# Graph attention layer, then a modulated attention and gated MLP block

A Trainium2 kernel in raw Bass, and a series of changes to it. Each change is traced through the code, then its result is given.

The kernel takes 64 graphs of 64 nodes in 16 groups of four and carries each group through a masked graph attention, a normalised and modulated self-attention, and a gated MLP with a residual in `X`. SP issues the DMAs, PE does the products and transposes, VectorE the maxima, normalisation and some evacuations, ACT the exponentials and biased copies, and Pool splits values into a high and a low part so that a product is the sum of three terms. Each engine has its own written-out instruction stream, with the stages of neighbouring groups interleaved. Buffers such as `h`, `k1`, `Kd1` and `Vd1` come in pairs chosen by `g % 2`, and the eight banks of `PS` are reused by hand. Counting semaphores alone order the engines and the DMAs.

## The inputs

The reference program's inputs, by name, type and shape:

~~~text
x: float32 [64, 64, 256]
cond_1024: float32 [64, 256]
mask_BxSxSx11_ik0: int32 [64, 64, 64, 11]
L0_cond_W_self: float32 [256, 512]
L0_cond_b_self: float32 [256]
L0_cond_w_bias: float32 [11]
L0_cond_b_bias: float32 []
L0_cond_Wq: float32 [2, 256, 256]
L0_cond_bq: float32 [2, 256]
L0_cond_Wk: float32 [2, 256, 256]
L0_cond_bk: float32 [2, 256]
L0_cond_Wout: float32 [2, 16, 16, 256]
L0_cond_bout: float32 [2, 256]
L1_cond_Wqkv: float32 [256, 768]
L1_cond_bqkv: float32 [768]
L1_cond_Wproj: float32 [256, 256]
L1_cond_bproj: float32 [256]
L1_cond_W1: float32 [256, 1024]
L1_cond_b1: float32 [1024]
L1_cond_W2: float32 [1024, 256]
L1_cond_b2: float32 [256]
L1_cond_Wt: float32 [256, 1536]
L1_cond_bt: float32 [1536]
L1_cond_g1: float32 [256]
L1_cond_be1: float32 [256]
L1_cond_g2: float32 [256]
L1_cond_be2: float32 [256]
~~~

## The kernel

This version passes the check below. Parts that the changes do not touch are left out, as marked.

~~~python
from contextlib import ExitStack
import numpy as np
import concourse.bass as bass
import concourse.mybir as mybir
F32 = mybir.dt.float32
F32R = mybir.dt.float32r
I32 = mybir.dt.int32
ALU = mybir.AluOpType
ACT = mybir.ActivationFunctionType
AX = mybir.AxisListType
NB = 64
N = 64
T = NB * N
M = 20
L = 11
GB = 4
GT = GB * N
NG = NB // GB
NT = 2 * NG
NEG = -9000000000000000.0
EPS = 1e-05
VEC = {}
# ... lines 23 to 27 left out
NV = _at
ROWS = ("bself", "bo0", "bo1", "btg1", "bproj", "btg2", "b2")
HP = 32
VE = 4 * 17
TERMS = ((0, 0), (0, 1), (1, 0))
def build(nc, xT, x, adj, condT, wSx_in, wSq_in, wL0, wT, wA, wM1, wM2, vecs, rows, ident_in, out):
    def dram(name, shape):
        t = nc.dram_tensor(name, shape, F32)
# ... lines 36 to 39 left out
    with ctx:
        def sem(name):
            return ctx.enter_context(nc.semaphore(name))
        def sems(name, n):
            return [sem(f"{name}{i}") for i in range(n)]
        PS = ctx.enter_context(nc.psum_tensor("PS", [128, 8, 512], F32))
        def sb(name, shape, dt=F32, on=ctx):
            return on.enter_context(nc.sbuf_tensor(name, shape, dt))
# ... lines 48 to 52 left out
        X = sb("X", [128, NT, 256])
# ... lines 54 to 118 left out
        wm1 = wms[:, 0:2048].rearrange("p (j n) -> p j n", j=2)
        wm2 = wms[:, 2048:4096].rearrange("p (j n) -> p j n", j=8)
        Xw = X[:, :, :].rearrange("p t f -> p (t f)")
        wt = Xw[:, 5120:8192].rearrange("p (j n) -> p j n", j=2)
        wSq = Xw[:, 4608:5120].rearrange("p (j n) -> p j n", j=2)
        cT = Xw[:, 4352:4480].rearrange("p (j b) -> p j b", j=2)
# ... lines 125 to 128 left out
        TP = Xw[:, 1536:2048].rearrange("p (c b) -> p c b", c=8)
        boT = Xw[:, 1024:1536]
        qbs = Xw[:, 0:1024].rearrange("p (g i f) -> p g i f", g=2, i=2)
        d_c, d_sq, d_sx, d_vec, d_gk, d_gv, d_gq, d_id, d_t, d_rows, d_qbm, d_gm, d_out = (
            sem(n) for n in ("d_c", "d_sq", "d_sx", "d_vec", "d_gk", "d_gv", "d_gq", "d_id", "d_t", "d_rows",
                             "d_qbm", "d_gm", "d_out"))
        d_ad = sem("d_ad")
        d_q, d_m1, d_m2 = (sems(n, 4) for n in ("d_q", "d_m1", "d_m2"))
        d_qb = sem("d_qb")
        d_x, d_xt, d_kd0, d_kd1, d_gt, d_gtm = (
            sems(n, k) for n, k in (("d_x", 3), ("d_xt", 2), ("d_kd0", 2), ("d_kd1", 2),
                                    ("d_gt", 2), ("d_gtm", 2)))
        s_qbm, s_qd, s_mod, s_gatem, s_self, s_tsf, s_K, s_V, s_Q, s_S, s_T, s_O = (
            sem(n) for n in ("s_qbm", "s_qd", "s_mod", "s_gatem", "s_self", "s_tsf", "s_K", "s_V", "s_Q", "s_S", "s_T", "s_O"))
        s_th, s_K1, s_Q1, s_V1, s_S1, s_T1, s_O1, s_R1, s_pj, s_m1, s_m2 = (
            sem(n) for n in ("s_th", "s_K1", "s_Q1", "s_V1", "s_S1", "s_T1", "s_O1", "s_R1", "s_pj", "s_m1", "s_m2"))
        s_warm, s_setup, s_wql, s_bo, s_si, s_silu, s_tp, s_ab, s_gs, s_qs = (
            sem(n) for n in ("s_warm", "s_setup", "s_wql", "s_bo", "s_si", "s_silu", "s_tp", "s_ab", "s_gs", "s_qs"))
        s_nz, s_sf, s_l2, s_l3, s_l4, s_bias, s_sb, s_mx, s_kr, s_rec, s_o, s_x1 = (
            sem(n) for n in ("s_nz", "s_sf", "s_l2", "s_l3", "s_l4", "s_bias", "s_sb", "s_mx", "s_kr", "s_rec", "s_o",
                             "s_x1"))
        s_bs, s_ba, s_be, s_xn, s_k1, s_m1x, s_d1, s_rc1, s_o1, s_y, s_gh, s_gl, s_y2 = (
            sem(n) for n in ("s_bs", "s_ba", "s_be", "s_xn", "s_k1", "s_m1x", "s_d1", "s_rc1", "s_o1", "s_y", "s_gh",
                             "s_gl", "s_y2"))
        s_ce, s_q4, s_wqh, s_adf, s_sfT, s_v0, s_q0, s_p, s_pt, s_wah, s_w1h, s_w2h = (
            sem(n) for n in ("s_ce", "s_q4", "s_wqh", "s_adf", "s_sfT", "s_v0", "s_q0", "s_p", "s_pt", "s_wah", "s_w1h", "s_w2h"))
        s_v1d = sem("s_v1d")
        s_hf, s_q1, s_v1, s_e1, s_pt1, s_ot, s_g = (
            sem(n) for n in ("s_hf", "s_q1", "s_v1", "s_e1", "s_pt1", "s_ot", "s_g"))
        s_half, s_sfh, s_sfl, s_zk, s_zv, s_vo, s_zk1, s_zv1, s_vo1, s_l1, s_sub, s_oa, s_us, s_u, s_wal, s_w1l, s_w2l = (
            sem(n) for n in ("s_half", "s_sfh", "s_sfl", "s_zk", "s_zv", "s_vo", "s_zk1", "s_zv1", "s_vo1", "s_l1", "s_sub", "s_oa", "s_us",
                             "s_u", "s_wal", "s_w1l", "s_w2l"))
        s_pw, s_hh, s_hl, s_xb, s_x2, s_oh, s_ol, s_xb2, s_x3 = (
            sem(n) for n in ("s_pw", "s_hh", "s_hl", "s_xb", "s_x2", "s_oh", "s_ol", "s_xb2", "s_x3"))
        def v(name, c=0, w=1):
            a = VEC[name][0] + c
            return vec[:, a:a + w]
# ... lines 166 to 172 left out
        def values_bank(g):
            return 2 if g == NG - 1 else 3
        def outputs_bank(g, i, r):
            return 2 * r if g == NG - 1 and i else 4 + 2 * i + r
        def turned_outputs_bank(g):
            return 2 if g == NG - 2 else 1
        def projection_bank(g):
            return 3 if g in (NG - 4, NG - 3) else 0
        def bank(g, q):
            return (q if q < 2 else 2 + q) if g == 0 else 4 + (q + 2) % 4
        @block.sync
        def _(e):
            def load_x(g):
                e.dma_start(xs[g % 3][:, :, :], xTv[:, :, g * GT:(g + 1) * GT]).then_inc(d_x[g % 3], 16)
            def load_adj(g):
                e.dma_start(ad[:, :, :], adjv[:, 2 * g:2 * g + 2, :]).then_inc(d_ad, 16)
            def load_query(g):
                q4 = qb_mem[g * GB:(g + 1) * GB, :].rearrange("(i b) f -> b i f", b=2)
                for b in range(2):
                    e.dma_start(qbt[64 * b:64 * b + 64, :, :], q4[b].unsqueeze(0).to_broadcast([64, 2, 256])
                                ).then_inc(d_qb, 16)
            def load_gate(g):
                q4 = gate_mem[g * GB:(g + 1) * GB, 0:512].rearrange("(i b) f -> b i f", b=2)
                for b in range(2):
                    e.dma_start(gt[g % 2][64 * b:64 * b + 64, :, :], q4[b].unsqueeze(0).to_broadcast([64, 2, 512])
                                ).then_inc(d_gt[g % 2], 16)
            def load_gate_mlp(g):
                q4 = gate_mem[g * GB:(g + 1) * GB, 512:1024].rearrange("(i b) f -> b i f", b=2)
                for b in range(2):
                    e.dma_start(gtm[g % 2][64 * b:64 * b + 64, :, :], q4[b].unsqueeze(0).to_broadcast([64, 2, 512])
                                ).then_inc(d_gtm[g % 2], 16)
# ... lines 204 to 240 left out
                    if k == 0:
                        e.wait_ge(s_wql, 1)
                    e.dma_start(wAs[:, :, k * 256:(k + 1) * 256], wA[:, :, k * 256:(k + 1) * 256]).then_inc(d_q[k], 16)
                if s == 3:
                    e.wait_ge(s_gs, 2)
                    e.dma_start(gate_mem, gS).then_inc(d_gm, 16)
                if s == 5:
                    e.wait_ge(d_gm, 16)
            def scatter(g):
                e.wait_ge(s_k1, g + 1)
                if g == 0:
                    e.wait_ge(s_zk1, 2)
                if g >= 2:
                    e.wait_ge(s_S1, 2 * (g - 1))
                for k in range(8):
                    e.dma_start(Kd1[g % 2][16 * k:16 * k + 16, :, :, 64 * (k % 2):64 * (k % 2) + 64].rearrange(
                        "p c b k -> p (c b) k"), k1[g % 2][16 * k:16 * k + 16, :, :].rearrange(
                            "p c (b k) -> p (c b) k", k=N)).then_inc(d_kd1[g % 2], 16)
            def att(s):
                if s < NG:
                    scatter(s)
                if s == 2:
                    e.wait_ge(s_x1, NT)
                    load_gate(0)
                    load_gate(1)
                if 3 <= s < 7:
                    k = s - 3
                    e.dma_start(wm1[:, :, k * 256:(k + 1) * 256], wM1[:, :, k * 256:(k + 1) * 256]).then_inc(d_m1[k], 16)
                if 8 <= s < 12:
                    k = s - 8
                    e.dma_start(wm2[:, 2 * k:2 * k + 2, :], wM2[:, 2 * k:2 * k + 2, :]).then_inc(d_m2[k], 16)
                if 5 <= s <= NG + 2:
                    e.wait_ge(s_x2, s - 4)
                    load_gate(s - 3)
                if s == 12:
                    load_gate_mlp(0)
                    load_gate_mlp(1)
            def mlp(s):
                if s <= NG:
                    e.wait_ge(s_x3, 2 * (s - 2))
                    load_gate_mlp(s - 1)
                store(s - 2)
            e.dma_start(cT, condT.rearrange("(c p) b -> p c b", p=128)).then_inc(d_c, 16)
            e.dma_start(wSq, wSq_in).then_inc(d_sq, 16)
            load_x(0)
            e.dma_start(wSx[:, :, :], wSx_in).then_inc(d_sx, 16)
            e.dma_start(vec[:, :], vecs).then_inc(d_vec, 16)
            e.dma_start(ident[:, :], ident_in).then_inc(d_id, 16)
            load_x(1)
            e.dma_start(wG[:, :, 0:512], wL0[:, :, 512:1024]).then_inc(d_gk, 16)
            e.dma_start(wG[:, :, 512:1024], wL0[:, :, 1024:1536]).then_inc(d_gv, 16)
            e.dma_start(wqs, wL0[:, :, 0:512]).then_inc(d_gq, 16)
            load_adj(0)
            load_x(2)
            e.dma_start(wt, wT).then_inc(d_t, 16)
            e.wait_ge(s_qs, 1)
            e.dma_start(qb_mem, qS).then_inc(d_qbm, 16)
            e.dma_start(rowB, rows[3:7, :].rearrange("k f -> (k f)").unsqueeze(0).to_broadcast([64, 1024])
                        ).then_inc(d_rows, 16)
            e.dma_start(boB[:, :], rows[0, :].unsqueeze(0).to_broadcast([128, 256])).then_inc(d_rows, 16)
            e.dma_start(boT, rows[1:3, :].rearrange("k f -> (k f)").unsqueeze(0).to_broadcast([128, 512])
                        ).then_inc(d_rows, 16)
            e.wait_ge(d_qbm, 16)
            load_query(2)
            for s in range(NG + 2):
                gat(s)
            scatter(0)
            for s in range(1, NG + 3):
                att(s)
            for g in range(2):
                e.wait_ge(s_x3, 2 * g + 2)
                load_gate_mlp(g + 2)
                store(g)
            store(2)
            for s in range(5, NG + 2):
                mlp(s)
            e.wait_ge(d_out, 16 * NT)
        @block.tensor
        def _(e):
# ... lines 320 to 327 left out
            def features(g, i):
# ... lines 329 to 332 left out
                if g == 1:
                    e.wait_ge(s_sf, i + 1)
                elif g:
                    e.wait_ge(s_q0, 2 * (g - 2) + i + 1)
                for j in range(2):
# ... lines 338 to 425 left out
            def weights_turned(g, i):
                e.wait_ge(s_p, 2 * g + i + 1)
                if i:
                    e.wait_ge(s_pt, 4 * g + 2)
                elif g:
                    e.wait_ge(s_o, 2 * g)
                p = t0[i][:, :, :, :].rearrange("p k h m -> p (k h m)")
                for r in range(2):
                    for c in range(4):
                        k = 4 * r + c
                        a = turn(PS[:, 6 + r, c * 128:(c + 1) * 128], p[:, k * 128:(k + 1) * 128])
                    a.then_inc(s_T, 1)
            def outputs(g, i):
                e.wait_ge(s_pt, 2 * (2 * g + i + 1))
                e.wait_ge(s_v0, g + 1)
                if g == 0:
                    e.wait_ge(s_vo, 4)
                if i == 0:
                    e.wait_ge(s_sb, 2 * g + 2)
                elif g == NG - 1:
                    e.wait_ge(s_k1, 2)
                    e.wait_ge(s_v1, 1)
                for r in range(2):
                    for c in range(4):
                        for b in range(2):
                            a = e.matmul(PS[64 * b:64 * b + 64, outputs_bank(g, i, r), c * VE:(c + 1) * VE],
                                         PT0[i][:, r, c * 128 + 64 * b:c * 128 + 64 * b + 64],
                                         Vd0[g % 2][:, 2 * i + b, 4 * r + c, :], start=True, stop=True)
                a.then_inc(s_O, 1)
            def modulation():
                e.wait_ge(d_t, 16)
                e.wait_ge(s_silu, 1)
                e.wait_ge(s_q4, 4)
                for k, m in enumerate((0, 1, 2, 3, 6, 7, 8, 9)):
                    for j in range(2):
                        a = e.matmul(PS[:, 4, k * 64:(k + 1) * 64], wt[:, j, m * 128:(m + 1) * 128], cE[:, j, :],
                                     start=j == 0, stop=j == 1)
                a.then_inc(s_mod, 1)
                for k, m in enumerate((2, 5)):
                    for j in range(2):
                        a = e.matmul(PS[0:64, 5, k * 256:(k + 1) * 256], cE[:, j, :], wt[:, j, m * 256:(m + 1) * 256],
                                     start=j == 0, stop=j == 1)
                a.then_inc(s_gatem, 1)
            def gat(s):
# ... lines 470 to 504 left out
                if s == 1:
                    modulation()
            def turn_norm(n):
                e.wait_ge(s_xn, 2 * n + 2)
                if n:
                    e.wait_ge(s_hf, n)
                    if n == NG + 2:
                        e.wait_ge(s_y, NG - 2)
                else:
                    e.wait_ge(s_v0, NG - 1)
                for i in range(2):
                    for c in range(2):
                        a = turn(PS[:, 3, c * GT + i * 128:c * GT + (i + 1) * 128], xn[n % 2][:, i, c * 128:(c + 1) * 128])
                a.then_inc(s_th, 1)
            def scores1(g, i):
                if i == 0:
                    e.wait_ge(s_q1, g + 1)
                    e.wait_ge(d_kd1[g % 2], 128 * (g // 2 + 1))
                    if g:
                        e.wait_ge(s_pt1, 2 * g)
                    else:
                        e.wait_ge(s_o, NT - 1)
                        e.wait_ge(s_pt, 4 * NG)
                else:
                    e.wait_ge(s_d1, 2 * g + 1)
                for c in range(2):
                    for b in range(2):
                        for r in range(4):
                            a = e.matmul(PS[64 * b:64 * b + 64, 4 + r, c * 128:(c + 1) * 128],
                                         q1[g % 2][32 * r:32 * r + 32, c, (2 * i + b) * N:(2 * i + b + 1) * N],
                                         Kd1[g % 2][32 * r:32 * r + 32, c, 2 * i + b, :], start=True, stop=True)
                a.then_inc(s_S1, 1)
            def keys1(g):
                e.wait_ge(s_hl, g + 1)
                if g == 0:
                    e.wait_ge(s_wal, 4)
                    e.wait_ge(s_q0, 2 * NG - 1)
                elif g >= 5:
                    e.wait_ge(s_y, g - 4)
                else:
                    e.wait_ge(s_k1, g)
                    if g == 2:
                        e.wait_ge(s_o, NT)
                for c in range(2):
                    a = product(PS[:, 0, c * GT:(c + 1) * GT],
                                lambda p, j: wAr[:, p, j, 256 + c * 128:256 + (c + 1) * 128],
                                lambda p, j: h[g % 2][:, p, j, :], 2)
                a.then_inc(s_K1, 1)
            def queries1(g):
                e.wait_ge(s_hl, g + 1)
                if g >= 3:
                    e.wait_ge(s_ot, g - 2)
                elif g:
                    e.wait_ge(s_q1, g)
                else:
                    e.wait_ge(s_q0, 2 * NG)
                for c in range(2):
                    a = product(PS[:, 1, c * GT:(c + 1) * GT], lambda p, j: wAr[:, p, j, c * 128:(c + 1) * 128],
                                lambda p, j: h[g % 2][:, p, j, :], 2)
                a.then_inc(s_Q1, 1)
            def values1(g):
                if g == 0:
                    e.wait_ge(s_v0, NG)
                elif g >= 2:
                    e.wait_ge(s_o1, 2 * (g - 1))
                else:
                    e.wait_ge(s_v1, 1)
                    e.wait_ge(s_o, NT)
                for i in range(2):
                    a = product(PS[:, 2, i * 256:(i + 1) * 256], lambda p, j: h[g % 2][:, p, j, i * 128:(i + 1) * 128],
                                lambda q, j: wAr[:, q, j, 768:1024], 2)
                a.then_inc(s_V1, 1)
            def weights_turned1(g, i):
                t = 2 * g + i
                e.wait_ge(s_e1, t + 1)
                if i == 0:
                    e.wait_ge(s_d1, t + 2)
                p = E1[i][:, :, :].rearrange("p h k -> p (h k)")
                for k in range(8):
                    a = turn(PS[:, 4 + 2 * i + k // 4, k % 4 * 128:(k % 4 + 1) * 128], p[:, k * 128:(k + 1) * 128])
                a.then_inc(s_T1, 1)
            def outputs1(g, i):
                t = 2 * g + i
                e.wait_ge(s_pt1, t + 1)
                if i == 0 and g < NG - 1:
                    e.wait_ge(s_v1, g + 2)
                    if g >= 1:
                        e.wait_ge(s_v1d, g)
                else:
                    e.wait_ge(s_o1, t)
                if t == NT - 2:
                    e.wait_ge(s_ot, NG - 1)
                for p in range(8):
                    for q in range(4):
                        a = e.matmul(PS[32 * q:32 * q + 32, 2, 34 * p:34 * p + 34], PT1[i][:, p, 32 * q:32 * q + 32],
                                     Vd1[g % 2][:, 2 * i + q // 2, p, :], start=True, stop=True)
                a.then_inc(s_O1, 1)
            def turn_outputs(g):
                e.wait_ge(s_o1, 2 * g + 2)
                if g < NG - 2:
                    e.wait_ge(s_q1, g + 3)
                elif g == NG - 1:
                    e.wait_ge(s_g, 4)
                for i in range(2):
# ... lines 609 to 611 left out
            def projection(g):
                e.wait_ge(s_ol, g + 1)
                if g < NG - 4:
                    e.wait_ge(s_k1, g + 5)
                elif g == NG - 4:
                    e.wait_ge(s_hf, NG + 2)
                elif g == NG - 3:
                    e.wait_ge(s_y, g)
                elif g == NG - 2:
                    e.wait_ge(s_g, 2)
                else:
                    e.wait_ge(s_y2, 1)
                for i in range(2):
                    for j in range(2):
                        for p, q in TERMS:
                            a = e.matmul(PS[:, projection_bank(g), i * 256:(i + 1) * 256], oT[:, q, j, i * 128:(i + 1) * 128],
                                         wAr[:, p, j, 512:768], start=j == 0 and p + q == 0, stop=j == 1 and p == 1)
                a.then_inc(s_pj, 1)
            def att(s):
                a = s - 2
                scores1(a, 0)
                outputs1(a - 1, 0)
                if 3 < s < NG:
                    keys1(s)
                elif s == NG:
                    hidden(0, 0)
                turn_norm(s + 1)
                scores1(a, 1)
                outputs1(a - 1, 1)
                if s > 3:
                    queries1(s - 1)
                    values1(s - 1)
                else:
                    keys1(s)
                weights_turned1(a, 0)
                weights_turned1(a, 1)
                if s == 3:
                    values1(s - 1)
                if a >= 2:
                    projection(a - 2)
                turn_outputs(a - 1)
            def hidden(g, q):
                if q == 0:
                    e.wait_ge(s_hl, NG + g + 1)
                    if g == 0:
                        e.wait_ge(s_w1l, 4)
                k = bank(g, q)
                if g:
                    if g == 1 and q < 2:
                        e.wait_ge(s_pt1, NT)
                    else:
                        e.wait_ge(s_g, 8 * (g - 1) + 2 * q + 2)
                elif q == 0:
                    e.wait_ge(s_y, NG - 4)
                elif q == 1:
                    e.wait_ge(s_ot, NG - 2)
                else:
                    e.wait_ge(s_pt1, NT - 1)
                for c in range(2):
                    m = 2 * q + c
                    a = product(PS[:, k, c * GT:(c + 1) * GT], lambda p, j: w1r[:, p, j, m * 128:(m + 1) * 128],
                                lambda p, j: h[g % 2][:, p, j, :], 2)
                a.then_inc(s_m1, 1)
            def second(g, i):
# ... lines 676 to 678 left out
                if g < 2 and i == 0:
                    e.wait_ge(s_y, NG - 1 + g)
                elif g < 1:
                    e.wait_ge(s_ot, NG)
                else:
# ... lines 684 to 689 left out
            def mlp(s):
                if s < NG:
                    turn_norm(NG + s)
                for k in range(2):
                    if 1 <= s <= NG:
                        hidden(s - 1, 2 * k)
                        hidden(s - 1, 2 * k + 1)
                    if s >= 2:
                        second(s - 2, k)
# ... lines 699 to 709 left out
            for s in range(1, NG):
                gat(s)
            turn_norm(0)
            gat(NG)
            keys1(0)
            queries1(0)
            scores(NG - 1, 0)
            turn_norm(2)
            values1(0)
            outputs(NG - 2, 1)
            scores(NG - 1, 1)
            weights_turned(NG - 1, 0)
            keys1(1)
            outputs(NG - 1, 0)
            weights_turned(NG - 1, 1)
            queries1(1)
            scores1(0, 0)
            outputs(NG - 1, 1)
            turn_norm(3)
            scores1(0, 1)
            values1(1)
            keys1(2)
            weights_turned1(0, 0)
            weights_turned1(0, 1)
            queries1(2)
            for s in range(3, NG + 1):
                att(s)
            scores1(NG - 1, 0)
            outputs1(NG - 2, 0)
            hidden(0, 1)
            scores1(NG - 1, 1)
            outputs1(NG - 2, 1)
            projection(NG - 3)
            weights_turned1(NG - 1, 0)
# ... lines 744 to 750 left out
            hidden(1, 1)
            turn_norm(NG + 2)
            hidden(1, 2)
            projection(NG - 2)
            hidden(1, 3)
            turn_outputs(NG - 1)
            second(0, 0)
            turn_norm(NG + 3)
            second(0, 1)
            hidden(2, 0)
# ... lines 761 to 765 left out
            second(1, 1)
            turn_norm(NG + 4)
            hidden(3, 0)
            hidden(3, 1)
# ... lines 770 to 776 left out
        def _(e):
# ... lines 778 to 790 left out
            def soften(g, i):
                t = 2 * g + i
                t3 = t0[i][:, :, :, 0:M]
                e.wait_ge(s_S, t + 1)
                e.wait_ge(s_bias, t + 1)
                e.tensor_tensor(t3, PS[:, 4:6, :].rearrange("p r (d x) -> p (r d) x", d=2)[:, :, 0:160].rearrange(
                    "p k (h m) -> p k h m", m=M), bias[g % 2][i][:, :, :].rearrange("p r (d m) -> p (r d) m", d=2)
                    .unsqueeze(2).to_broadcast([128, 4, 8, M]), ALU.add).then_inc(s_sb, 1)
                e.wait_ge(s_sb, t + 1)
                e.tensor_reduce(mx0[i][:, :], t3.rearrange("p k h m -> p (k h) m"), AX.X, ALU.max).then_inc(s_mx, 1)
# ... lines 801 to 808 left out
            def weigh_last():
# ... lines 810 to 820 left out
                a.then_inc(s_o, 1)
            def rectify(g, i):
                t = 2 * g + i
                e.wait_ge(s_u, t + 1)
                e.wait_ge(d_xt[g % 2], 16 * (g // 2 + 1))
                e.scalar_tensor_tensor(out=X[:, t, :], in0=u0[i][:, :], scalar=0.0, in1=X[:, t, :], op0=ALU.max,
                                       op1=ALU.add).then_inc(s_x1, 1)
# ... lines 828 to 943 left out
            def statistics(n):
                g = n % NG
                for i in range(2):
                    if n < NG:
                        e.wait_ge(s_x1, 2 * g + i + 1)
                    else:
                        e.wait_ge(s_x2, g + 1)
                    e.bn_stats(st[i][:, :], X[:, 2 * g + i, :]).then_inc(s_bs, 1)
                for i in range(2):
                    e.wait_ge(s_bs, 2 * n + i + 1)
                    e.bn_aggr(mv[n % 2][:, i, :], st[i][:, :]).then_inc(s_ba, 1)
                e.wait_ge(s_ba, 2 * n + 2)
                e.tensor_scalar(mv[n % 2][:, :, 1], mv[n % 2][:, :, 1], EPS, None, ALU.add).then_inc(s_be, 1)
            def normalize(n):
                e.wait_ge(s_pw, n + 1)
                if n >= 2:
                    e.wait_ge(s_th, n - 1)
                for i in range(2):
                    e.tensor_scalar(xn[n % 2][:, i, :], X[:, 2 * (n % NG) + i, :], mv[n % 2][:, i, 0:1], rs[n % 2][:, i:i + 1],
                                    ALU.subtract, ALU.mult).then_inc(s_xn, 1)
# ... lines 964 to 967 left out
            def maximum(g, i):
                e.wait_ge(s_S1, 2 * g + i + 1)
                e.tensor_reduce(by_row_tile(mx1[i]), scores_of(), AX.X, ALU.max).then_inc(s_m1x, 1)
            def difference(g, i):
                e.wait_ge(s_m1x, 2 * g + i + 1)
                e.tensor_tensor(E1[i][:, :, :].rearrange("p (r h) k -> p r h k", r=4), scores_of(), spread(by_row_tile(mx1[i]), N),
                                ALU.subtract).then_inc(s_d1, 1)
            def keys1(g):
                e.wait_ge(s_K1, g + 1)
                if g >= 2:
                    e.wait_ge(d_kd1[g % 2], 128 * (g // 2))
                e.tensor_tensor(k1[g % 2][:, :, :], PS[:, 0, :].rearrange("p (c t) -> p c t", c=2),
                                spread(v("bqkv", 2, 2), GT), ALU.add).then_inc(s_k1, 1)
            def odd_values1(g):
                e.wait_ge(s_V1, g + 1)
                for o in range(2):
                    a = e.tensor_copy(
                        Vd1[g % 2][64 * o:64 * o + 64, 1:4:2, :, 17 * o:17 * o + 16],
                        PS[64:128, 2, :].rearrange("p (i x) -> p i x", i=2)[:, :, 128 * o:128 * o + 128]
                        .rearrange("p i (k e) -> p i k e", e=16))
                a.then_inc(s_v1d, 1)
            def weigh1(g, i):
                t = 2 * g + i
# ... lines 991 to 996 left out
            def gate(g):
                e.wait_ge(s_pj, g + 1)
                e.wait_ge(d_gt[g % 2], 32 * (g // 2 + 1))
                if g:
                    e.wait_ge(s_x2, g)
                e.tensor_tensor(y1[:, :, :], PS[:, projection_bank(g), :].rearrange("p (i f) -> p i f", i=2), gt[g % 2][:, :, 0:256],
                                ALU.mult).then_inc(s_y, 1)
            def att(s):
                a = s - 2
                maximum(a, 0)
                difference(a, 0)
                weigh1(a - 1, 0)
                maximum(a, 1)
                if s == 3:
                    difference(a, 1)
                    weigh1(a - 1, 1)
                else:
                    weigh1(a - 1, 1)
                    difference(a, 1)
                if s < NG:
                    keys1(s)
                statistics(s + 2)
                odd_values1(s - 1)
                normalize(s + 2)
                if a >= 2:
                    gate(a - 2)
            def split_hidden(g, q):
                n = 4 * g + q
                if n == 0:
                    e.wait_ge(s_w2l, 4)
                e.wait_ge(s_g, 2 * n + 2)
                if g >= 2:
                    e.wait_ge(s_m2, 2 * (g - 1))
                elif g:
                    e.wait_ge(s_S1, NT)
                at = g2[g % 2]
                e.tensor_copy(at[:, 0, 2 * q:2 * q + 2, :], g32[q % 2][:, :, :]).then_inc(s_gh, 1)
                e.wait_ge(s_gh, n + 1)
                e.tensor_tensor(at[:, 1, 2 * q:2 * q + 2, :], g32[q % 2][:, :, :], at[:, 0, 2 * q:2 * q + 2, :],
                                ALU.subtract).then_inc(s_gl, 1)
# ... lines 1037 to 1048 left out
            def mlp(s):
                if 1 <= s <= NG:
                    split_hidden(s - 1, 0)
                    split_hidden(s - 1, 1)
                if s < NG - 1:
                    statistics(NG + s + 1)
                if s >= 2:
                    gate2(s - 2, 0)
                if 1 <= s <= NG:
                    split_hidden(s - 1, 2)
                if s < NG - 1:
                    normalize(NG + s + 1)
                if 1 <= s <= NG:
                    split_hidden(s - 1, 3)
                if s >= 2:
                    gate2(s - 2, 1)
# ... lines 1065 to 1068 left out
            e.wait_ge(s_zv, 2)
            for r in range(4):
                for i in range(2):
                    a = e.memset(Vd0[i][HP * r:HP * r + M, :, :, 17 * r + 16:17 * r + 17], 1.0)
                a.then_inc(s_vo, 1)
            gat(0)
            for s in range(1, NG + 1):
                gat(s)
            normalize(3)
            soften(NG - 1, 0)
            rectify(NG - 3, 1)
            keys1(0)
            weigh(NG - 2, 1)
            soften(NG - 1, 1)
            keys1(1)
            weigh(NG - 1, 0)
            rectify(NG - 2, 0)
            maximum(0, 0)
            difference(0, 0)
            weigh_last()
            rectify(NG - 2, 1)
            maximum(0, 1)
            difference(0, 1)
            keys1(2)
            rectify(NG - 1, 0)
            rectify(NG - 1, 1)
            statistics(4)
            normalize(4)
            for s in range(3, NG + 1):
                att(s)
            maximum(NG - 1, 0)
            difference(NG - 1, 0)
            weigh1(NG - 2, 0)
            maximum(NG - 1, 1)
            difference(NG - 1, 1)
# ... lines 1104 to 1113 left out
            split_hidden(1, 0)
            normalize(NG + 3)
            split_hidden(1, 1)
            gate2(0, 0)
# ... lines 1118 to 1123 left out
            split_hidden(2, 1)
            normalize(NG + 4)
            split_hidden(2, 2)
            gate2(1, 0)
# ... lines 1128 to 1140 left out
        def _(e):
            def exps(g, i):
                t3 = t0[i][:, :, :, 0:M].rearrange("p k h m -> p (k h) m")
                e.wait_ge(s_sub, 2 * g + i + 1)
                e.activation(t3, t3, ACT.Exp).then_inc(s_p, 1)
# ... lines 1146 to 1165 left out
            def weights_turned(g, i):
                for r in range(2):
                    e.wait_ge(s_T, 4 * g + 2 * i + r + 1)
                    e.activation(PT0[i][:, r, :], PS[:, 6 + r, :], ACT.Copy).then_inc(s_pt, 1)
# ... lines 1170 to 1219 left out
            def modulate(n):
                A, B = (mA1, mB1) if n < NG else (mA2, mB2)
                g = n % NG
                e.wait_ge(s_th, n + 1)
                if n == 0:
                    e.wait_ge(s_ab, 8)
                for c in range(2):
                    for b in range(GB):
                        k = g * GB + b
                        a = e.activation(hf[n % 2][:, c, b * N:(b + 1) * N], PS[:, 3, c * GT + b * N:c * GT + (b + 1) * N],
                                         ACT.Identity, bias=B[:, c, k:k + 1], scale=A[:, c, k:k + 1])
                a.then_inc(s_hf, 1)
            def exps1(g, i):
                e.wait_ge(s_d1, 2 * g + i + 1)
                e.activation(E1[i][:, :, :], E1[i][:, :, :], ACT.Exp).then_inc(s_e1, 1)
            def queries1(g):
                e.wait_ge(s_Q1, g + 1)
                for c in range(2):
                    a = e.activation(q1[g % 2][:, c, :], PS[:, 1, c * GT:(c + 1) * GT], ACT.Identity,
                                     bias=bqs[:, 4 + c:5 + c], scale=0.25)
                a.then_inc(s_q1, 1)
            def values1(g):
                e.wait_ge(s_V1, g + 1)
                if g == 0:
                    e.wait_ge(s_vo1, 2)
                for o in range(2):
                    for b in range(2 if g < 2 else 1):
                        a = e.activation(
                            Vd1[g % 2][64 * o:64 * o + 64, b:4:2, :, 17 * o:17 * o + 16],
                            PS[64 * b:64 * b + 64, 2, :].rearrange("p (i x) -> p i x", i=2)[:, :, 128 * o:128 * o + 128]
                            .rearrange("p i (k e) -> p i k e", e=16), ACT.Copy)
                a.then_inc(s_v1, 1)
            def weights_turned1(g, i):
                e.wait_ge(s_T1, 2 * g + i + 1)
                e.activation(PT1[i][:, :, :], PS[:, 4 + 2 * i:6 + 2 * i, :].rearrange("p r (k t) -> p (r k) t", t=128), ACT.Copy
                             ).then_inc(s_pt1, 1)
            def outputs1(g):
                e.wait_ge(s_R1, g + 1)
                if g:
                    e.wait_ge(s_ol, g)
                for c in range(2):
                    a = e.activation(oTf[:, c, :], PS[:, turned_outputs_bank(g), c * GT:(c + 1) * GT], ACT.Identity, bias=v("bqkv", 4 + c))
                a.then_inc(s_ot, 1)
            def att(s):
                a = s - 2
                exps1(a, 0)
                modulate(s + 1)
                if s > 3:
                    queries1(s - 1)
                exps1(a, 1)
                weights_turned1(a, 0)
                weights_turned1(a, 1)
                values1(s - 1)
                outputs1(a - 1)
                if 4 <= s < 8:
                    k = s - 4
                    e.wait_ge(d_m1[k], 16)
                    e.activation(w1r[:, 0, :, k * 256:(k + 1) * 256], wm1[:, :, k * 256:(k + 1) * 256], ACT.Copy
                                 ).then_inc(s_w1h, 1)
                if 9 <= s < 13:
                    k = s - 9
                    e.wait_ge(d_m2[k], 16)
                    e.activation(w2r[:, 0, 2 * k:2 * k + 2, :], wm2[:, 2 * k:2 * k + 2, :], ACT.Copy).then_inc(s_w2h, 1)
            def gelus(g, q):
                n = 4 * g + q
# ... lines 1285 to 1290 left out
            def mlp(s):
                if s < NG:
                    modulate(NG + s)
                if 1 <= s <= NG:
                    for q in range(4):
                        gelus(s - 1, q)
# ... lines 1297 to 1305 left out
            for s in range(1, NG):
                gat(s)
            modulate(0)
            gat(NG)
            modulate(1)
            queries1(0)
            modulate(2)
            exps(NG - 1, 0)
            values1(0)
            weights_turned(NG - 1, 0)
            exps(NG - 1, 1)
            weights_turned(NG - 1, 1)
            queries1(1)
            exps1(0, 0)
            modulate(3)
            exps1(0, 1)
            weights_turned1(0, 0)
            weights_turned1(0, 1)
            values1(1)
            queries1(2)
            for s in range(3, NG + 1):
                att(s)
            exps1(NG - 1, 0)
            exps1(NG - 1, 1)
            weights_turned1(NG - 1, 0)
            weights_turned1(NG - 1, 1)
            outputs1(NG - 2)
            for q in range(4):
                gelus(0, q)
            gelus(1, 0)
            modulate(NG + 2)
            gelus(1, 1)
            gelus(1, 2)
            outputs1(NG - 1)
            gelus(1, 3)
            modulate(NG + 3)
            for q in range(4):
                gelus(2, q)
            modulate(NG + 4)
            for q in range(4):
                gelus(3, q)
# ... lines 1347 to 1349 left out
        def _(e):
# ... lines 1351 to 1367 left out
            def difference(g, i):
                t3 = t0[i][:, :, :, 0:M].rearrange("p k h m -> p (k h) m")
                e.wait_ge(s_mx, 2 * g + i + 1)
                e.tensor_tensor(t3, t3, spread(mx0[i][:, :], M), ALU.subtract).then_inc(s_sub, 1)
# ... lines 1372 to 1385 left out
            def gat(s):
# ... lines 1387 to 1412 left out
                if 0 <= a < NG:
                    gather(a, 0)
            def root(n):
                e.wait_ge(s_be, n + 1)
                e.tensor_tensor(rs[n % 2][:, :], mv[n % 2][:, :, 1], half[:, :], ALU.pow).then_inc(s_pw, 1)
            def halves(n):
                e.wait_ge(s_hf, n + 1)
                if 2 <= n <= NG + 1:
                    e.wait_ge(s_V1, n - 1)
                e.tensor_copy(h[n % 2][:, 0, :, :], hf[n % 2][:, :, :]).then_inc(s_hh, 1)
                e.wait_ge(s_hh, n + 1)
                e.tensor_tensor(h[n % 2][:, 1, :, :], hf[n % 2][:, :, :], h[n % 2][:, 0, :, :], ALU.subtract).then_inc(s_hl, 1)
# ... lines 1425 to 1431 left out
            def bias(g):
                e.wait_ge(d_gt[g % 2], 32 * (g // 2 + 1))
                e.wait_ge(s_xn, 2 * g + 2)
                e.tensor_tensor(X[:, 2 * g:2 * g + 2, :], X[:, 2 * g:2 * g + 2, :], gt[g % 2][:, :, 256:512], ALU.add
                                ).then_inc(s_xb, 1)
            def residual(g):
                e.wait_ge(s_xb, g + 1)
                e.wait_ge(s_y, g + 1)
                e.tensor_tensor(X[:, 2 * g:2 * g + 2, :], X[:, 2 * g:2 * g + 2, :], y1[:, :, :], ALU.add
                                ).then_inc(s_x2, 1)
            def att(s):
                a = s - 2
                if 2 <= a <= NG + 1:
                    bias(a - 2)
                halves(s + 1)
                root(s + 2)
                if 2 <= a <= NG + 1:
                    residual(a - 2)
                if 1 <= a <= NG:
                    output_halves(a - 1)
                if 4 <= s < 8:
                    k = s - 4
                    e.wait_ge(s_w1h, k + 1)
                    e.tensor_tensor(w1r[:, 1, :, k * 256:(k + 1) * 256], wm1[:, :, k * 256:(k + 1) * 256],
                                    w1r[:, 0, :, k * 256:(k + 1) * 256], ALU.subtract).then_inc(s_w1l, 1)
                if 9 <= s < 13:
                    k = s - 9
                    e.wait_ge(s_w2h, k + 1)
                    e.tensor_tensor(w2r[:, 1, 2 * k:2 * k + 2, :], wm2[:, 2 * k:2 * k + 2, :], w2r[:, 0, 2 * k:2 * k + 2, :],
                                    ALU.subtract).then_inc(s_w2l, 1)
            def bias2(g):
# ... lines 1463 to 1474 left out
            def mlp(s):
                if s < NG:
                    halves(NG + s)
                bias2(s - 2)
                if s < NG - 1:
                    root(NG + s + 1)
                residual2(s - 2)
            e.memset(half[:, :], -0.5).then_inc(s_half, 1)
# ... lines 1483 to 1524 left out
def kernel(**inputs):
# ... lines 1526 to 1530 left out
    def column(b):
        return b.reshape(-1, 128).T
# ... lines 1533 to 1565 left out
    args = [nc.dram_tensor(k, w.shape, mybir.dt.from_np(w.dtype), kind="ExternalInput").ap() for k, w in arrays.items()]
    out = nc.dram_tensor("out_0", (T, 256), F32, kind="ExternalOutput").ap()
# ... lines 1568 to 1571 left out
~~~

## The check

Each version is built for the chip and then run in the instruction-level simulator with its race detector on. The run must end, and the outputs must be finite and agree with the reference within bounds. A version can fail by a data race (a PSUM bank conflict among them), a semaphore race, a deadlock, NaN or inf, wrong values, a read of memory that it has not written, or a refusal by the build. The simulator fills memory that was never written with NaN and refuses most reads of bytes that still belong to an earlier tile.

## Change 1, to the kernel above

~~~diff
--- before.py
+++ after.py
@@ -257,6 +257,9 @@
                         "p c b k -> p (c b) k"), k1[g % 2][16 * k:16 * k + 16, :, :].rearrange(
                             "p c (b k) -> p (c b) k", k=N)).then_inc(d_kd1[g % 2], 16)
             def att(s):
+                if 5 <= s <= NG + 2:
+                    e.wait_ge(s_x2, s - 4)
+                    load_gate(s - 3)
                 if s < NG:
                     scatter(s)
                 if s == 2:
@@ -269,12 +272,8 @@
                 if 8 <= s < 12:
                     k = s - 8
                     e.dma_start(wm2[:, 2 * k:2 * k + 2, :], wM2[:, 2 * k:2 * k + 2, :]).then_inc(d_m2[k], 16)
-                if 5 <= s <= NG + 2:
-                    e.wait_ge(s_x2, s - 4)
-                    load_gate(s - 3)
-                if s == 12:
-                    load_gate_mlp(0)
-                    load_gate_mlp(1)
+                if s == 12 or s == 14:
+                    load_gate_mlp(s // 2 - 6)
             def mlp(s):
                 if s <= NG:
                     e.wait_ge(s_x3, 2 * (s - 2))
@@ -292,9 +291,10 @@
             e.dma_start(wqs, wL0[:, :, 0:512]).then_inc(d_gq, 16)
             load_adj(0)
             load_x(2)
-            e.dma_start(wt, wT).then_inc(d_t, 16)
+            e.dma_start(wt[:, :, 0:768], wT[:, :, 0:768]).then_inc(d_t, 16)
             e.wait_ge(s_qs, 1)
             e.dma_start(qb_mem, qS).then_inc(d_qbm, 16)
+            e.dma_start(wt[:, :, 768:1536], wT[:, :, 768:1536]).then_inc(d_t, 16)
             e.dma_start(rowB, rows[3:7, :].rearrange("k f -> (k f)").unsqueeze(0).to_broadcast([64, 1024])
                         ).then_inc(d_rows, 16)
             e.dma_start(boB[:, :], rows[0, :].unsqueeze(0).to_broadcast([128, 256])).then_inc(d_rows, 16)
@@ -457,6 +457,8 @@
                 e.wait_ge(s_silu, 1)
                 e.wait_ge(s_q4, 4)
                 for k, m in enumerate((0, 1, 2, 3, 6, 7, 8, 9)):
+                    if m == 6:
+                        e.wait_ge(d_t, 32)
                     for j in range(2):
                         a = e.matmul(PS[:, 4, k * 64:(k + 1) * 64], wt[:, j, m * 128:(m + 1) * 128], cE[:, j, :],
                                      start=j == 0, stop=j == 1)
@@ -588,8 +590,7 @@
                 e.wait_ge(s_pt1, t + 1)
                 if i == 0 and g < NG - 1:
                     e.wait_ge(s_v1, g + 2)
-                    if g >= 1:
-                        e.wait_ge(s_v1d, g)
+                    e.wait_ge(s_v1d, g + 1)
                 else:
                     e.wait_ge(s_o1, t)
                 if t == NT - 2:
@@ -631,18 +632,16 @@
                 a = s - 2
                 scores1(a, 0)
                 outputs1(a - 1, 0)
-                if 3 < s < NG:
+                if s < NG:
                     keys1(s)
-                elif s == NG:
+                else:
                     hidden(0, 0)
                 turn_norm(s + 1)
                 scores1(a, 1)
                 outputs1(a - 1, 1)
+                queries1(s - 1)
                 if s > 3:
-                    queries1(s - 1)
                     values1(s - 1)
-                else:
-                    keys1(s)
                 weights_turned1(a, 0)
                 weights_turned1(a, 1)
                 if s == 3:
@@ -722,16 +721,15 @@
             keys1(1)
             outputs(NG - 1, 0)
             weights_turned(NG - 1, 1)
-            queries1(1)
+            turn_norm(3)
             scores1(0, 0)
             outputs(NG - 1, 1)
-            turn_norm(3)
+            queries1(1)
             scores1(0, 1)
             values1(1)
             keys1(2)
             weights_turned1(0, 0)
             weights_turned1(0, 1)
-            queries1(2)
             for s in range(3, NG + 1):
                 att(s)
             scores1(NG - 1, 0)
@@ -1089,6 +1087,7 @@
             rectify(NG - 2, 1)
             maximum(0, 1)
             difference(0, 1)
+            odd_values1(1)
             keys1(2)
             rectify(NG - 1, 0)
             rectify(NG - 1, 1)
@@ -1243,7 +1242,7 @@
                 if g == 0:
                     e.wait_ge(s_vo1, 2)
                 for o in range(2):
-                    for b in range(2 if g < 2 else 1):
+                    for b in range(1 if g else 2):
                         a = e.activation(
                             Vd1[g % 2][64 * o:64 * o + 64, b:4:2, :, 17 * o:17 * o + 16],
                             PS[64 * b:64 * b + 64, 2, :].rearrange("p (i x) -> p i x", i=2)[:, :, 128 * o:128 * o + 128]
@@ -1264,8 +1263,7 @@
                 a = s - 2
                 exps1(a, 0)
                 modulate(s + 1)
-                if s > 3:
-                    queries1(s - 1)
+                queries1(s - 1)
                 exps1(a, 1)
                 weights_turned1(a, 0)
                 weights_turned1(a, 1)
@@ -1315,14 +1313,13 @@
             weights_turned(NG - 1, 0)
             exps(NG - 1, 1)
             weights_turned(NG - 1, 1)
+            modulate(3)
+            exps1(0, 0)
             queries1(1)
-            exps1(0, 0)
-            modulate(3)
             exps1(0, 1)
             weights_turned1(0, 0)
             weights_turned1(0, 1)
             values1(1)
-            queries1(2)
             for s in range(3, NG + 1):
                 att(s)
             exps1(NG - 1, 0)
@@ -1443,8 +1440,12 @@
                 a = s - 2
                 if 2 <= a <= NG + 1:
                     bias(a - 2)
-                halves(s + 1)
-                root(s + 2)
+                if s == 3:
+                    root(s + 2)
+                    halves(s + 1)
+                else:
+                    halves(s + 1)
+                    root(s + 2)
                 if 2 <= a <= NG + 1:
                     residual(a - 2)
                 if 1 <= a <= NG:
~~~

The change splits the `wt` load into two DMAs that both increment `d_t`, gives the odd half of `values1(1)` to VectorE through `odd_values1(1)`, and reorders gate loads, keys, queries and norms around `att`. Two things are to be checked: whether `d_t` at 16 proves that columns 0 to 767 of `wt` have landed, and whether `s_v1d` at `g + 1` is reachable before each `outputs1(g, 0)`.

SP issues `wt[:, :, 0:768]` with `.then_inc(d_t, 16)`, waits for `s_qs`, issues `qb_mem`, then issues `wt[:, :, 768:1536]` with the same `.then_inc(d_t, 16)`. Neither step between them waits on `d_t`, so both loads can be in flight together. In `modulation`, PE waits for `d_t` at 16 and reads columns 0 to 511; only before `m == 6` does it wait for 32.

The Trainium skill's page "DMA: Bandwidth & Descriptors" says that a DMA's 16 is made of separate engine increments and that two DMAs sharing a semaphore can fill each other's count. Ten increments of the first load and six of the second make 16 while part of columns 0 to 767 is missing. The wait at 16 proves neither load.

`odd_values1(1)` stands in VectorE's prologue and `att(s)` adds `odd_values1(s - 1)`, so `s_v1d` equals m after `odd_values1(m)`. Its source `values1(g + 1)` is ahead of `outputs1(g, 0)` in PE's stream, so `g + 1` is reachable. Of the two places, `d_t` is the one at fault.

Verdict: it fails with a semaphore race.

Result: the version failed with a semaphore race.

~~~text
SemaphoreRace: PE (I-812) waits for semaphore $108 d_t >= 16, which can be met by SP (I-64) (incremented it to 16) and also by SP (I-67) (incremented it to 32): on hardware the wait may pass after either.
~~~

## Change 2, to the kernel above

This one passes the check and is taken as given; a later change starts from it.

~~~diff
--- before.py
+++ after.py
@@ -153,6 +153,7 @@
         s_ce, s_q4, s_wqh, s_adf, s_sfT, s_v0, s_q0, s_p, s_pt, s_wah, s_w1h, s_w2h = (
             sem(n) for n in ("s_ce", "s_q4", "s_wqh", "s_adf", "s_sfT", "s_v0", "s_q0", "s_p", "s_pt", "s_wah", "s_w1h", "s_w2h"))
         s_v1d = sem("s_v1d")
+        d_t2 = sem("d_t2")
         s_hf, s_q1, s_v1, s_e1, s_pt1, s_ot, s_g = (
             sem(n) for n in ("s_hf", "s_q1", "s_v1", "s_e1", "s_pt1", "s_ot", "s_g"))
         s_half, s_sfh, s_sfl, s_zk, s_zv, s_vo, s_zk1, s_zv1, s_vo1, s_l1, s_sub, s_oa, s_us, s_u, s_wal, s_w1l, s_w2l = (
~~~

## Change 3, on top of change 2

~~~diff
--- before.py
+++ after.py
@@ -293,9 +293,10 @@
             e.dma_start(wqs, wL0[:, :, 0:512]).then_inc(d_gq, 16)
             load_adj(0)
             load_x(2)
-            e.dma_start(wt, wT).then_inc(d_t, 16)
+            e.dma_start(wt[:, :, 0:768], wT[:, :, 0:768]).then_inc(d_t, 16)
             e.wait_ge(s_qs, 1)
             e.dma_start(qb_mem, qS).then_inc(d_qbm, 16)
+            e.dma_start(wt[:, :, 768:1536], wT[:, :, 768:1536]).then_inc(d_t2, 16)
             e.dma_start(rowB, rows[3:7, :].rearrange("k f -> (k f)").unsqueeze(0).to_broadcast([64, 1024])
                         ).then_inc(d_rows, 16)
             e.dma_start(boB[:, :], rows[0, :].unsqueeze(0).to_broadcast([128, 256])).then_inc(d_rows, 16)
@@ -458,6 +459,8 @@
                 e.wait_ge(s_silu, 1)
                 e.wait_ge(s_q4, 4)
                 for k, m in enumerate((0, 1, 2, 3, 6, 7, 8, 9)):
+                    if m == 6:
+                        e.wait_ge(d_t2, 16)
                     for j in range(2):
                         a = e.matmul(PS[:, 4, k * 64:(k + 1) * 64], wt[:, j, m * 128:(m + 1) * 128], cE[:, j, :],
                                      start=j == 0, stop=j == 1)
@@ -589,8 +592,7 @@
                 e.wait_ge(s_pt1, t + 1)
                 if i == 0 and g < NG - 1:
                     e.wait_ge(s_v1, g + 2)
-                    if g >= 1:
-                        e.wait_ge(s_v1d, g)
+                    e.wait_ge(s_v1d, g + 1)
                 else:
                     e.wait_ge(s_o1, t)
                 if t == NT - 2:
@@ -632,18 +634,16 @@
                 a = s - 2
                 scores1(a, 0)
                 outputs1(a - 1, 0)
-                if 3 < s < NG:
+                if s < NG:
                     keys1(s)
-                elif s == NG:
+                else:
                     hidden(0, 0)
                 turn_norm(s + 1)
                 scores1(a, 1)
                 outputs1(a - 1, 1)
+                queries1(s - 1)
                 if s > 3:
-                    queries1(s - 1)
                     values1(s - 1)
-                else:
-                    keys1(s)
                 weights_turned1(a, 0)
                 weights_turned1(a, 1)
                 if s == 3:
@@ -723,16 +723,15 @@
             keys1(1)
             outputs(NG - 1, 0)
             weights_turned(NG - 1, 1)
-            queries1(1)
+            turn_norm(3)
             scores1(0, 0)
             outputs(NG - 1, 1)
-            turn_norm(3)
+            queries1(1)
             scores1(0, 1)
             values1(1)
             keys1(2)
             weights_turned1(0, 0)
             weights_turned1(0, 1)
-            queries1(2)
             for s in range(3, NG + 1):
                 att(s)
             scores1(NG - 1, 0)
@@ -1090,6 +1089,7 @@
             rectify(NG - 2, 1)
             maximum(0, 1)
             difference(0, 1)
+            odd_values1(1)
             keys1(2)
             rectify(NG - 1, 0)
             rectify(NG - 1, 1)
@@ -1244,7 +1244,7 @@
                 if g == 0:
                     e.wait_ge(s_vo1, 2)
                 for o in range(2):
-                    for b in range(2 if g < 2 else 1):
+                    for b in range(1 if g else 2):
                         a = e.activation(
                             Vd1[g % 2][64 * o:64 * o + 64, b:4:2, :, 17 * o:17 * o + 16],
                             PS[64 * b:64 * b + 64, 2, :].rearrange("p (i x) -> p i x", i=2)[:, :, 128 * o:128 * o + 128]
@@ -1265,8 +1265,7 @@
                 a = s - 2
                 exps1(a, 0)
                 modulate(s + 1)
-                if s > 3:
-                    queries1(s - 1)
+                queries1(s - 1)
                 exps1(a, 1)
                 weights_turned1(a, 0)
                 weights_turned1(a, 1)
@@ -1316,14 +1315,13 @@
             weights_turned(NG - 1, 0)
             exps(NG - 1, 1)
             weights_turned(NG - 1, 1)
+            modulate(3)
+            exps1(0, 0)
             queries1(1)
-            exps1(0, 0)
-            modulate(3)
             exps1(0, 1)
             weights_turned1(0, 0)
             weights_turned1(0, 1)
             values1(1)
-            queries1(2)
             for s in range(3, NG + 1):
                 att(s)
             exps1(NG - 1, 0)
@@ -1444,8 +1442,12 @@
                 a = s - 2
                 if 2 <= a <= NG + 1:
                     bias(a - 2)
-                halves(s + 1)
-                root(s + 2)
+                if s == 3:
+                    root(s + 2)
+                    halves(s + 1)
+                else:
+                    halves(s + 1)
+                    root(s + 2)
                 if 2 <= a <= NG + 1:
                     residual(a - 2)
                 if 1 <= a <= NG:
~~~

The change splits the `wt` load over `d_t` and `d_t2`, moves the odd half of `values1(1)` to VectorE as `odd_values1(1)`, and reorders keys, queries and norms around `att`. Two things are to be checked: whether `odd_values1(1)` writes `Vd1[1]` only after that buffer's initial fills, and whether every read of `wt` columns 768 to 1535 follows the wait on `d_t2`.

`odd_values1(1)` writes blocks `1:4:2` of `Vd1[1]` and waits for `s_V1` at 2. The guard on the fills is `e.wait_ge(s_vo1, 2)` in ACT's `values1(0)`; in the version it starts from, that guard already lets ACT write all four blocks of `Vd1[1]`. PE's `values1(1)`, which posts the second `s_V1`, waits for `s_v1` at 1, and `values1(0)` posts that after its guard. The chain puts the fills first. ACT keeps blocks 0 and 2 from partitions 0 to 63 of bank 2 and VectorE reads partitions 64 to 127, so quadrants and destinations are disjoint. `outputs1(0, 0)` waits for both, `s_v1` at 2 and `s_v1d` at 1; both copies need PE's `values1(1)`, which stands ahead of `outputs1(0, 0)` in PE's stream, so the waits can be met.

In `modulation`, m = 0 to 3 stop at column 511. The wait on `d_t2` precedes m = 6 to 9, columns 768 to 1279, and the gate loop's 1280 to 1535.

In the reordered part, `queries1(2)` writes bank 1 after `s_q1` at 2, `turn_outputs(0)` waits for `s_q1` at 3, and `queries1(3)` waits for `s_ot` at 1, so each writer of that bank follows ACT's read.

Verdict: it passes the check.

Result: the version passed the check.

## Change 4, on top of change 3

~~~diff
--- before.py
+++ after.py
@@ -248,7 +248,6 @@
                 if s == 5:
                     e.wait_ge(d_gm, 16)
             def scatter(g):
-                e.wait_ge(s_k1, g + 1)
                 if g == 0:
                     e.wait_ge(s_zk1, 2)
                 if g >= 2:
@@ -306,6 +305,7 @@
             load_query(2)
             for s in range(NG + 2):
                 gat(s)
+            e.wait_ge(s_k1, 1)
             scatter(0)
             for s in range(1, NG + 3):
                 att(s)
@@ -1016,8 +1016,14 @@
                 if s < NG:
                     keys1(s)
                 statistics(s + 2)
-                odd_values1(s - 1)
-                normalize(s + 2)
+                if s == 3:
+                    normalize(s + 2)
+                    rectify(NG - 1, 0)
+                    rectify(NG - 1, 1)
+                    odd_values1(s - 1)
+                else:
+                    odd_values1(s - 1)
+                    normalize(s + 2)
                 if a >= 2:
                     gate(a - 2)
             def split_hidden(g, q):
@@ -1075,9 +1081,9 @@
             for s in range(1, NG + 1):
                 gat(s)
             normalize(3)
+            keys1(0)
             soften(NG - 1, 0)
             rectify(NG - 3, 1)
-            keys1(0)
             weigh(NG - 2, 1)
             soften(NG - 1, 1)
             keys1(1)
@@ -1091,8 +1097,6 @@
             difference(0, 1)
             odd_values1(1)
             keys1(2)
-            rectify(NG - 1, 0)
-            rectify(NG - 1, 1)
             statistics(4)
             normalize(4)
             for s in range(3, NG + 1):
@@ -1265,8 +1269,12 @@
                 a = s - 2
                 exps1(a, 0)
                 modulate(s + 1)
-                queries1(s - 1)
-                exps1(a, 1)
+                if s == 3:
+                    exps1(a, 1)
+                    queries1(s - 1)
+                else:
+                    queries1(s - 1)
+                    exps1(a, 1)
                 weights_turned1(a, 0)
                 weights_turned1(a, 1)
                 values1(s - 1)
~~~

The change takes the `s_k1` wait out of `scatter`, places one before `scatter(0)`, and reorders `keys1(0)`, the last two `rectify` calls, `normalize(5)`, `odd_values1(2)` and `exps1(1, 1)`. Two things are to be checked: whether `s_x1` can still reach `NT` for the gate loads without a cycle of waits, and whether every `scatter(g)` reads `k1[g % 2]` only after `keys1(g)` has written it.

`rectify(NG - 1, 0)` and `rectify(NG - 1, 1)`, the 31st and 32nd increments of `s_x1`, now stand in VectorE's `att(3)` behind `normalize(5)`. SP waits for `NT` = 32 in `att(2)`, after `scatter(0)` to `scatter(2)`. Ahead of the two calls, `keys1(3)` needs `d_kd1[1]` at 128, from `scatter(1)`, and `normalize(5)` needs Pool's `root(5)`, which precedes `halves(4)` at s = 3. The gate loads behind the wait serve Pool's `bias(0)` in `att(4)`. No circle forms here.

`scatter(g)` no longer waits for `s_k1`; one `e.wait_ge(s_k1, 1)` stands before `scatter(0)`. SP then enters `att(1)` and calls `scatter(1)`, where g = 1 skips the waits on `s_zk1` and `s_S1`. Its DMAs read `k1[1]`, written by `keys1(1)`, the second increment of `s_k1`.

When `s_k1` turns 1, VectorE still has `soften(NG - 1, 0)` ahead. ACT's `exps(NG - 1, 0)` needs it, PE's `weights_turned(NG - 1, 0)` needs that, and PE's `keys1(1)` comes after. SP is held by none of this, so `scatter(1)` reads memory that `keys1(1)` has not written.

Verdict: it reads memory that it has not written, or goes out of bounds.

Result: the version read memory that it had not written, or went out of bounds.

~~~text
RuntimeError: Attempt to read data for sbuf tensor k11 (id: 94) accessed memory that's potentially conflicting with
  - xs0 (line 47, 
~~~
